# A change to a kernel

A Trainium2 kernel in raw Bass for eight cores. Each change is traced through the code before it is run; then its result is given, and at the end why.

## The inputs

From the reference program:

~~~python
kernel_name = 'mk_seq_postln_d1_jaxref_1024_e19dae'
def setup_inputs(seed: int = 0):
    np.random.seed(seed)
    _w = jnp.asarray
    def _L0_attn_setup():
        import jax, jax.numpy as jnp
        import numpy as np
        B, T, D, H = (4, 8192, 1024, 16)
        EPS = 1e-05
        key = jax.random.key(seed)
        ks = jax.random.split(key, 10)
        s = 1.0 / np.sqrt(D)
        return {'x': jax.random.normal(ks[0], (B, T, D), jnp.float32), 'Wq': jax.random.normal(ks[1], (D, D), jnp.float32) * s, 'bq': jax.random.normal(ks[2], (D,), jnp.float32) * 0.01, 'Wk': jax.random.normal(ks[3], (D, D), jnp.float32) * s, 'bk': jax.random.normal(ks[4], (D,), jnp.float32) * 0.01, 'Wv': jax.random.normal(ks[5], (D, D), jnp.float32) * s, 'bv': jax.random.normal(ks[6], (D,), jnp.float32) * 0.01, 'Wh': jax.random.normal(ks[7], (D, D), jnp.float32) * s, 'bh': jax.random.normal(ks[8], (D,), jnp.float32) * 0.01, 'gamma': jnp.ones((D,), jnp.float32), 'beta': jnp.zeros((D,), jnp.float32)}
    _L0_attn_in = _L0_attn_setup()
    def _L0_ffn_setup():
        import jax, jax.numpy as jnp
        import numpy as np
        EPS = 1e-05
        def _quantize(W):
            gamma = jnp.mean(jnp.abs(W))
            return jnp.clip(jnp.round(W / (gamma + EPS)), -1.0, 1.0)
        key = jax.random.key(seed)
        k_x, k_w1, k_b1, k_w2, k_b2 = jax.random.split(key, 5)
        n_embd = 1024
        d_ff = 4 * n_embd
        B, S = (4, 4096)
        bound1 = 1.0 / np.sqrt(n_embd)
        bound2 = 1.0 / np.sqrt(d_ff)
        x = jax.random.normal(k_x, (B, S, n_embd), dtype=jnp.float32)
        W1 = jax.random.uniform(k_w1, (d_ff, n_embd), jnp.float32, -bound1, bound1)
        b1 = jax.random.uniform(k_b1, (d_ff,), jnp.float32, -bound1, bound1)
        W2 = jax.random.uniform(k_w2, (n_embd, d_ff), jnp.float32, -bound2, bound2)
        b2 = jax.random.uniform(k_b2, (n_embd,), jnp.float32, -bound2, bound2)
        return {'x': x, 'W1': W1, 'b1': b1, 'W2': W2, 'b2': b2}
    _L0_ffn_in = _L0_ffn_setup()
    _d = {
        "L0_attn_x": _L0_attn_in["x"],
        "L0_attn_Wq": _L0_attn_in["Wq"],
        "L0_attn_bq": _L0_attn_in["bq"],
        "L0_attn_Wk": _L0_attn_in["Wk"],
        "L0_attn_bk": _L0_attn_in["bk"],
        "L0_attn_Wv": _L0_attn_in["Wv"],
        "L0_attn_bv": _L0_attn_in["bv"],
        "L0_attn_Wh": _L0_attn_in["Wh"],
        "L0_attn_bh": _L0_attn_in["bh"],
        "L0_attn_gamma": _L0_attn_in["gamma"],
        "L0_attn_beta": _L0_attn_in["beta"],
        "L0_ffn_W1": _L0_ffn_in["W1"],
        "L0_ffn_b1": _L0_ffn_in["b1"],
        "L0_ffn_W2": _L0_ffn_in["W2"],
        "L0_ffn_b2": _L0_ffn_in["b2"],
    }
    _x0 = _d["L0_attn_x"]
    _d["L0_attn_x"] = jax.random.normal(jax.random.fold_in(jax.random.key(seed), 1), (32, 2048, 1024), dtype=_x0.dtype)
    del _x0
    return _d
~~~

## The kernel

This version passes the check below. Parts that the changes do not touch are left out, as marked.

~~~python
import contextlib
import numpy as np
import concourse.bass as bass
import concourse.mybir as mybir
from concourse.bass_utils import run_bass_kernel_spmd
F32 = mybir.dt.float32
BF16 = mybir.dt.bfloat16
F16 = mybir.dt.float16
F8 = mybir.dt.float8e4
AF = mybir.ActivationFunctionType
ALU = mybir.AluOpType
AX = mybir.AxisListType
P = 128
D = 1024
# ... lines 15 to 17 left out
FF = 4096
FCN = FF // P
EPS = 1e-5
NG = 16
XS = 256.0
XFW = 14 * 512
NR = 2
QW = 17 * P
WNAMES = ("WkT", "WvT", "WqT", "WhT")
BIAS = ("bk", "bv", "bq", "bh")
def build_nc(B, T):
    TPB = T // P
    NT = B * TPB
    NP = NT // 2
# ... lines 32 to 37 stand in the diff
    ident_d = nc.dram_tensor("ident", [P, P], F32, kind="ExternalInput").ap()
    w_d = {}
    for nm, shp in [("WqT", [D, D]), ("bq", [D]), ("WkT", [D, D]), ("bk", [D]),
                    ("WvT", [D, D]), ("bv", [D]), ("WhT", [D, D]), ("bh", [D]),
                    ("gamma", [D]), ("beta", [D]),
                    ("W1T", [D, FF]), ("b1", [FF]), ("W2T", [FF, D]), ("b2", [D])]:
        w_d[nm] = nc.dram_tensor(nm, shp, F32, kind="ExternalInput").ap()
    out_d = nc.dram_tensor("out", [B, T, D], F32, kind="ExternalOutput").ap()
    x2_d = nc.dram_tensor("x2scr", [B, T, D], F32, kind="Internal").ap()
# ... lines 47 to 52 stand in the diff
        return dram[b, r:r + P, :]
    def w1_tile(t):
        return w_d["W1T"][(t // 4) * P:(t // 4 + 1) * P, (t % 4) * 1024:(t % 4 + 1) * 1024]
    def w2_tile(t):
        return w_d["W2T"][t * P:(t + 1) * P, :]
    with contextlib.ExitStack() as es:
        def place(at, tensors):
            made = []
            for name, shape, dt, size in tensors:
                made.append(nc.alloc_sbuf_tensor_at(name, [P] + shape, dt, offset=at))
                at += (size + 63) // 64 * 64
            assert at <= nc.sbuf_usable_end, at - nc.sbuf_usable_end
            return made, at
        base = (nc.sbuf_base + 63) // 64 * 64
        (id32, ones32, ones16, b1c, sm, st_r, st_b, st_e, bnst, mv, gcol, bt, gc, m6, m6r, sel), base = place(
            base, [
                ("id32", [P], F32, 512), ("ones32", [P], F32, 512), ("ones16", [P], BF16, 256),
                ("b1c", [FCN], F32, 128), ("sm", [152], F32, 608), ("st_r", [NT], F32, 4 * NT),
                ("st_b", [NT], F32, 4 * NT), ("st_e", [NT], F32, 4 * NT), ("bnst", [2, 12], F32, 96),
                ("mv", [2, 8], F32, 64), ("gcol", [2 * FCN], F32, 256),
                ("bt", [DC, 2], F32, 64), ("gc", [DC], F32, 32), ("m6", [6], F32, 24), ("m6r", [6], F32, 24),
                ("sel", [8], F32, 32)])
        (WF, aXT, BROW, HR, KB0, KB1, KB2, VB0, VB1, VB2, aT), abase = place(base, [
            ("WF", [2, 7, 2, 4, 512], BF16, 114688), ("aXT", [56, P], F16, 14336), ("BROW", [2, 1024], BF16, 4096),
            ("HR", [1024], BF16, 2048)] + [(f"KB{i}", [1024], F32, 4096) for i in range(3)]
            + [(f"VB{i}", [1024], F32, 4096) for i in range(3)] + [("aT", [512], F32, 2048)])
        KB, VB = (KB0, KB1, KB2), (VB0, VB1, VB2)
        (aSTG, XA, XB, EK0, EK1, V160, V161, AST, GW), _ = place(abase, [
            ("aSTG", [14, 512], F16, 14336), ("XA", [1024], F32, 4096), ("XB", [1024], F32, 4096),
            ("EK0", [2048], BF16, 4096), ("EK1", [2048], BF16, 4096), ("V160", [2048], BF16, 4096),
            ("V161", [2048], BF16, 4096), ("AST", [2, 1024], BF16, 4096), ("GW", [1024], F32, 4096)])
        EK, V16 = (EK0, EK1), (V160, V161)
        (WL0, WL1), _ = place(abase + 14336 + 8192, [("WL0", [2, 1024], F32, 8192), ("WL1", [2, 1024], F32, 8192)])
# ... lines 86 to 112 stand in the diff
        P_V = es.enter_context(nc.psum_tensor("P_V", [P, 1024], F32))
        P_A = es.enter_context(nc.psum_tensor("P_A", [P, 512], F32))
        P_SP = es.enter_context(nc.psum_tensor("P_SP", [P, 512], F32))
        P_T = es.enter_context(nc.psum_tensor("P_T", [P, 1024], F32))
        BX = (P_K[:, 0:512], P_V[:, 512:1024])
        BY = (P_K[:, 512:1024], P_A[:, :])
        BZ = (P_V[:, 0:512], P_SP[:, :])
        P_O = (P_K, P_V)
        X_P, Y_P, Z_P = (P_A, P_SP), P_T[:, 0:512], P_T[:, 512:1024]
        d_c0, d_c1, d_c2, d_b1 = sem("d_c0"), sem("d_c1"), sem("d_c2"), sem("d_b1")
# ... lines 123 to 129 stand in the diff
        d_out = (sem("d_out0"), sem("d_out1"))
        v_const, pe_br, v_brow = sem("v_const"), sem("pe_br"), sem("v_brow")
        s_ws, v_wcomb, s_whi, v_wf = sem("s_ws"), sem("v_wcomb"), sem("s_whi"), sem("v_wf")
        v_var, s_std, v_stat, s_xh = sem("v_var"), sem("s_std"), sem("v_stat"), sem("s_xh")
        v_acomb, s_ahi, v_alo = sem("v_acomb"), sem("s_ahi"), sem("v_alo")
        pe_2, pe_5, pe_7 = ((sem("pe_2a"), sem("pe_2b")), (sem("pe_5a"), sem("pe_5b")), (sem("pe_7a"), sem("pe_7b")))
        pe_3, pe_4 = (sem("pe_3a"), sem("pe_3b")), (sem("pe_4a"), sem("pe_4b"))
        pe_1, pe_6 = (sem("pe_1a"), sem("pe_1b")), (sem("pe_6a"), sem("pe_6b"))
        s_n1, s_n2, s_n3 = ((sem("s_n1a"), sem("s_n1b")), (sem("s_n2a"), sem("s_n2b")), (sem("s_n3a"), sem("s_n3b")))
        v_q11, v_q22 = (sem("v_q11a"), sem("v_q11b")), (sem("v_q22a"), sem("v_q22b"))
        v_q12, s_c21 = (sem("v_q12a"), sem("v_q12b")), (sem("s_c21a"), sem("s_c21b"))
        v_sub, s_exp, s_ehi, v_elo = sem("v_sub"), sem("s_exp"), sem("s_ehi"), sem("v_elo")
        v_vp, s_vhi, v_vlo, pe_a, v_asb = sem("v_vp"), sem("s_vhi"), sem("v_vlo"), sem("pe_a"), sem("v_asb")
# ... lines 143 to 150 stand in the diff
                                                           sem("pe_p7"), sem("pe_p3"), sem("pe_p4"))
        s_1, s_2, s_3, s_h1, s_h21, s_h22 = (sem("s_1"), sem("s_2"), sem("s_3"), sem("s_h1"), sem("s_h21"),
                                             sem("s_h22"))
        v_c11, v_c22, v_c12, v_ring, v_store = sem("v_c11"), sem("v_c22"), sem("v_c12"), sem("v_ring"), sem("v_store")
        pe_ring, pe_end, pe_most = sem("pe_ring"), sem("pe_end"), sem("pe_most")
        d_res, g_b2 = (sem("d_res0"), sem("d_res1")), sem("g_b2")
        v_r2, v_var3, s_std3, v_o = sem("v_r2"), sem("v_var3"), sem("s_std3"), sem("v_o")
# ... lines 158 to 160 left out
        GT0 = 112
        c128 = sm[:, 144:146]
        negc = sm[:, 146:148]
# ... lines 164 to 173 left out
        F_P1, F_P2, F_P3, F_P4, F_P5, F_P6, F_P7 = range(7)
        FORMS = (F_P5, F_P1, F_P6, F_P7, F_P3, F_P2, F_P4)
        FPOS = {F_P1: 0, F_P2: 1, F_P6: 2, F_P5: 3, F_P7: 4, F_P3: 5, F_P4: 6}
# ... lines 177 to 189 stand in the diff
                         allow_slow_non_contiguous=True).then_inc(d_c1, 16)
            sp.dma_start(out=bt[:, :, 0:1], in_=w_d["beta"].rearrange("(c p one) -> p c one", p=P, one=1),
                         allow_slow_non_contiguous=True).then_inc(d_c2, 16)
            sp.dma_start(out=b1c[:, :], in_=w_d["b1"].rearrange("(c p) -> p c", p=P),
# ... lines 194 to 205 left out
            def q_in(p, u):
                m = 2 * p + 1 - (1 - u)
                sp.wait_ge(d_qst[u], 16 * (p + 1))
                if m >= 2:
                    sp.wait_ge(pe_y, m - 1)
                sp.dma_start_transpose(out=QT[u][:, :, :], in_=q_d[m]).then_inc(d_qt[u], 16)
# ... lines 212 to 214 left out
            for n in range(2 * NP):
# ... lines 216 to 220 left out
                if ps == 1 and p >= 1:
                    q_in(p - 1, 0)
                if n + 1 < 2 * NP:
                    aforms_in(n + 1, 1)
# ... lines 225 to 263 stand in the diff
                    forms_out(2 * s + 3)
        def gpsimd_program(g):
            def x_in(q):
                if q >= 1:
                    g.wait_ge(v_alo, 7 * q)
                g.dma_start(out=XA[:, :], in_=rows(x_d, 2 * q)).then_inc(d_xa, 16)
# ... lines 270 to 290 left out
            for p in range(NP):
                for t in range(GPP * p, GPP * (p + 1)):
# ... lines 293 to 298 left out
                    if t == GPP * p and p >= 2 and (p - 1) % PPB == 0:
                        b = (p - 1) // PPB - 1
                        g.wait_ge(v_asb, b + 1)
                        g.dma_start(out=a_d[b], in_=AST[:, :, :].rearrange("p a b -> p (a b)")).then_inc(d_ast, 16)
            g.wait_ge(v_asb, B)
            g.dma_start(out=a_d[B - 1], in_=AST[:, :, :].rearrange("p a b -> p (a b)")).then_inc(d_ast, 16)
            bias_in(2)
            for i in range(8, 16):
                w_in(i)
# ... lines 308 to 327 stand in the diff
                        if m == 0:
                            g.wait_ge(v_wf, 7 * 16)
                            g.wait_ge(pe_br, 16)
                        if m >= 4:
                            g.wait_ge(d_x2st[m % 4], 16 * (m // 4))
# ... lines 333 to 345 stand in the diff
                if e >= 2:
                    g.wait_ge(d_out[e % 2], 16 * (e // 2))
                g.dma_start(out=RES[e % 2][:, :], in_=rows(x2_d, tile_of(s, hi, sub))).then_inc(d_res[e % 2], 16)
                g.wait_ge(d_res[e % 2], 16 * (e // 2 + 1))
                g.tensor_tensor(out=RES[e % 2][:, :], in0=RES[e % 2][:, :], in1=b2b[:, :],
                                op=ALU.add).then_inc(g_b2, 1)
                if e >= 1:
                    s1, hi1, sub1 = (e - 1) // 4, ((e - 1) // 2) % 2, (e - 1) % 2
# ... lines 354 to 360 left out
        def vector_program(v):
# ... lines 362 to 402 left out
            def aforms(q):
                xal, xah, xbl, xbh = XA[:, 0:512], XA[:, 512:1024], XB[:, 0:512], XB[:, 512:1024]
# ... lines 405 to 506 left out
            def copy_A(b):
# ... lines 508 to 510 left out
                for lo in range(2):
                    for e in range(2):
# ... lines 513 to 518 left out
                        else:
                            ins = v.scalar_tensor_tensor(out=dst[1], in0=src, scalar=1.0 / XS, in1=dst[0],
# ... lines 521 to 536 left out
            for p in range(NP + 1):
                live, prev, ahead = p < NP, p >= 1, p + 2 < NP
# ... lines 539 to 586 left out
            v.tensor_scalar(out=st_e[:, :], in0=st_e[:, :], scalar1=EPS, scalar2=None, op0=ALU.mult)
            v.tensor_tensor(out=hc16[:, 4, :], in0=st_r[:, :], in1=hc16[:, 3, :], op=ALU.subtract)
            v.scalar_tensor_tensor(out=hc16[:, 1, :], in0=st_b[:, :], scalar=-1.0, in1=hc16[:, 0, :],
                                   op0=ALU.mult, op1=ALU.subtract)
# ... lines 591 to 596 stand in the diff
                v.tensor_scalar(out=c_rcp(u), in0=c_rcp(u), scalar1=st_r[:, t:t + 1], scalar2=None, op0=ALU.mult)
                v.drain()
                v.tensor_tensor(out=heads(qb[:, :]), in0=heads(qb[:, :]), in1=per_head(c_rcp(u)),
                                op=ALU.mult).then_inc(v_qn, 1)
# ... lines 601 to 626 left out
            def z_end(p, u):
                v.wait_ge(s_std2, 2 * p + u + 1)
                v.reciprocal(out=mv[:, u, 3:4], in_=mv[:, u, 2:3])
# ... lines 630 to 635 stand in the diff
                if live:
                    c11(0, n)
                if prev:
# ... lines 639 to 647 left out
                if last:
                    z_end(p - 2, 0)
# ... lines 650 to 655 stand in the diff
                    c22(0, n)
                    c22(1, n)
# ... lines 658 to 664 left out
                if prev:
                    sm_qlo(p - 1, 1)
                    z_res(p - 1, 1)
# ... lines 668 to 710 stand in the diff
                        F_P3: xb[:, 512:1024], F_P2: xa[:, 512:1024], F_P4: xa[:, 512:1024]}[f]
# ... lines 712 to 719 stand in the diff
                    v.tensor_tensor(out=xa[:, 0:512], in0=xb[:, 512:1024], in1=T1B[:, :],
                                    op=ALU.subtract).then_inc(v_comb, 1)
                if f == F_P7:
                    v.tensor_tensor(out=xb[:, 0:512], in0=xb[:, 512:1024], in1=xb[:, 0:512],
                                    op=ALU.subtract).then_inc(v_comb, 1)
# ... lines 725 to 727 left out
            def form_lo(n, k):
                f = FORMS[k]
                v.wait_ge(s_fhi, 7 * n + k + 1)
                v.scalar_tensor_tensor(out=STG[:, 2 * f + 1, :], in0=form_src(f), scalar=XS,
                                       in1=STG[:, 2 * f, :], op0=ALU.mult, op1=ALU.subtract).then_inc(v_flo, 1)
                v.drain()
# ... lines 734 to 746 stand in the diff
                v.wait_ge(g_b2, e + 1)
                if hi == 0 and sub == 1:
                    v.wait_ge(pe_ring, NG * (s + 1))
                else:
                    v.wait_ge(pe_end, 3 * s + 1 + hi * (1 + sub))
                v.tensor_tensor(out=r[:, :], in0=r[:, :], in1=P_O[sub][:, :], op=ALU.add).then_inc(v_r2, 1)
# ... lines 753 to 809 left out
        def scalar_program(a):
# ... lines 811 to 906 left out
            for p in range(NP + 1):
                live, prev, ahead = p < NP, p >= 1, p + 2 < NP
# ... lines 909 to 956 left out
            def sqrt2(p, u):
                t = tile_no(p, u)
                a.wait_ge(v_var2, 2 * p + u + 1)
                a.activation(out=mv[:, u, 2:3], in_=mv[:, u, 1:2], func=AF.Sqrt, bias=st_e[:, t:t + 1],
                             scale=1.0).then_inc(s_std2, 1)
            def x2(p, u):
                m = 2 * p + u
# ... lines 964 to 969 stand in the diff
                if live:
                    keep1(0, NP + p)
                if prev:
# ... lines 973 to 993 left out
                if live:
                    c21(1, NP + p)
                if prev:
# ... lines 997 to 1018 stand in the diff
                    xp = X_P[n % 2]
                    hc = HC[:, n % 2, :, :]
# ... lines 1021 to 1023 left out
                    a.copy(out=SNAP[:, 0, :], in_=xp[:, 0:256]).then_inc(s_1, 1)
# ... lines 1025 to 1035 left out
                    a.activation(out=hc[:, 3, :], in_=hc[:, 3, :], func=AF.Relu, bias=b1c[:, NG + g:NG + g + 1],
                                 scale=1.0 / XS).then_inc(s_h22, 1)
# ... lines 1038 to 1040 left out
                    a.activation(out=hc[:, 2, :], in_=xp[:, 0:256], func=AF.Relu, bias=b1c[:, NG + g:NG + g + 1],
                                 scale=1.0 / XS).then_inc(s_h21, 1)
                    a.wait_ge(v_c12, n + 1)
                    a.activation(out=hc[:, 0:2, :], in_=hc[:, 0:2, :], func=AF.Relu, bias=b1c[:, g:g + 1],
                                 scale=1.0 / XS).then_inc(s_h1, 1)
                for e in range(4 * s, 4 * s + (4 if s == NSUP - 1 else 3)):
                    sqrt3(e)
        def tensor_program(pe):
            def bias_row(i):
# ... lines 1050 to 1056 left out
                for c in range(2):
                    for nh in range(2):
                        ins = pe.matmul(out=P_T[0:m, nh * 512:(nh + 1) * 512],
# ... lines 1060 to 1062 left out
                if kc == 3:
                    pe.wait_ge(d_br, 16 * (w + 1))
                    for nh in range(2):
                        ins = pe.matmul(out=P_T[0:m, nh * 512:(nh + 1) * 512],
# ... lines 1067 to 1073 left out
            def product(s, f, bank, start, stop):
                for kc in range(4):
                    for xp, wp in ((0, 0), (1, 0), (0, 1)):
                        ins = pe.matmul(out=bank, lhsT=aXT[:, (2 * FPOS[f] + xp) * 4 + kc, :],
# ... lines 1078 to 1080 left out
            def outer_A(p, u):
# ... lines 1082 to 1087 left out
                for h in range(H):
                    hp = (h % 2) * 64
                    for pi, (lo, ro) in enumerate(((0, 0), (1024, 0), (0, 1024))):
                        ins = pe.matmul(out=P_T[hp:hp + 64, (h // 2) * 64:(h // 2) * 64 + 64],
# ... lines 1092 to 1095 left out
                                        tile_position=(0, hp), skip_group_check=True)
                ins.then_inc(pe_a, 1)
            def q_times_A(p, u):
# ... lines 1099 to 1106 stand in the diff
                              rhs=HR[:, nh * 512:(nh + 1) * 512], start=True, stop=False, skip_group_check=True)
# ... lines 1108 to 1114 stand in the diff
            for i in range(8):
                bias_row(i)
            for n in range(2 * NP):
                ps, p = n // NP, n % NP
                if ps == 1 and p == 0:
                    outer_A(NP - 1, 0)
# ... lines 1121 to 1126 stand in the diff
                    biased = not (plain and s == 1)
                    if p == 0:
                        pe.wait_ge(v_wf, 28 * (2 * ps + s + 1))
                        pe.wait_ge(v_brow, 2 * ps + s + 1)
# ... lines 1131 to 1158 left out
                for s in range(2):
# ... lines 1160 to 1163 left out
                    product(s, F_P4, BX[s], False, True).then_inc(pe_4[s], 1)
                for s in range(2):
                    pe.wait_ge(v_q22[s], n + 1)
                    product(s, F_P3, BZ[s], False, True).then_inc(pe_3[s], 1)
                if not plain and p >= 1:
                    outer_A(p - 1, 1)
# ... lines 1170 to 1178 stand in the diff
                        ins = pe.matmul(out=out[:, 0:256], lhsT=W1F[:, f, kc, g * 128:(g + 1) * 128],
                                        rhs=XT[:, (2 * f + part) * 4 + kc, :],
                                        start=start and kc == 0 and part == 0,
                                        stop=stop and kc == 3 and part == 1, skip_group_check=True)
                ins.then_inc(done, 1)
            def second_lo(s, g, frm, to):
# ... lines 1185 to 1189 left out
                for m in range(frm, to):
# ... lines 1191 to 1193 left out
                    ins = pe.matmul(out=P_O[sub][:, nh * 512:(nh + 1) * 512],
# ... lines 1195 to 1202 left out
            def second_hi(s, sub, frm, to):
# ... lines 1204 to 1207 left out
                for m in range(frm, to):
                    g, ft, part, nh = m // 8, m // 4 % 2, m // 2 % 2, m % 2
                    ins = pe.matmul(out=P_O[sub][:, nh * 512:(nh + 1) * 512],
# ... lines 1211 to 1215 left out
                    if m == 95 and sub == 1:
                        ins.then_inc(pe_most, 1)
                    if m == 127:
                        ins.then_inc(pe_end, 1)
            def second(s, g, frm, to):
                if g >= 2:
# ... lines 1222 to 1234 stand in the diff
                    if n >= 1:
                        pe.wait_ge(v_c11, n)
                    product(F_P2, g, Y_P, True, True, pe_p2)
# ... lines 1238 to 1255 left out
        with nc.Block() as block:
            @block.sync
            def _(h):
                sync_program(h)
            @block.gpsimd
            def _(h):
                gpsimd_program(h)
            @block.vector
            def _(h):
                vector_program(h)
            @block.scalar
            def _(h):
                scalar_program(h)
            @block.tensor
            def _(h):
# ... lines 1271 to 1301 left out
~~~

## The check

Each version is built for the chip and then run in the instruction-level simulator with its race detector on. The run must end, and the outputs must be finite and agree with the reference within bounds. A version can fail by a data race, a semaphore race, a deadlock, NaN or inf, wrong values, a read of memory that it has not written, or a refusal by the build. The simulator fills memory that was never written with NaN and refuses most reads of bytes that still belong to an earlier tile. The race detector takes semaphore waits and drains, with what follows from them, as order. Queue order serves between TensorE's matmuls and transposes, except in the row-tile case below; on another engine it does not order a compute instruction's write after an earlier compute instruction's read, whatever the distance. It also counts as data races, when nothing orders them, two engines on one PSUM bank and 32-partition quadrant, reads included; two matmuls from different row tiles of one tiling mode into one bank and quadrant; and two Pool instructions in which different Q7 cores both read or both write the same 16 partitions, the cores being counted from each operand's start partition. A wait on an engine's compute instruction covers its earlier compute instructions. Most reads of SBUF or PSUM bytes last written under another tensor's name are refused, padding included.

## Change 1, to the kernel above

~~~diff
--- before.py
+++ after.py
@@ -32,6 +32,7 @@
     PPB = TPB // 2
     NSUP = NT // 4
     GPP = 2 * FCN // NP
+    QPP = FCN // NP
     assert T % 512 == 0 and 2 * FCN == GPP * NP
     nc = bass.Bass("TRN2", target_bir_lowering=False)
     x_d = nc.dram_tensor("x", [B, T, D], F32, kind="ExternalInput").ap()
@@ -47,6 +48,8 @@
     aform_d = nc.dram_tensor("aform", [NP, P, XFW], F16, kind="Internal").ap()
     xform_d = nc.dram_tensor("xform", [NT // 2, P, XFW], F16, kind="Internal").ap()
     a_d = nc.dram_tensor("ascr", [B, P, 2048], BF16, kind="Internal").ap()
+    w1f_d = nc.dram_tensor("w1fscr", [4, P, 7, 4, 512], F8, kind="Internal").ap()
+    w2q_d = nc.dram_tensor("w2qscr", [FCN, P, 1024], F8, kind="Internal").ap()
     q_d = nc.dram_tensor("qscr", [NT, P, QW], BF16, kind="Internal").ap()
     def rows(dram, i):
         b, r = i // TPB, (i % TPB) * P
@@ -86,27 +89,28 @@
         (WS0,), _ = place(abase - 2048 - 4096 * 6, [("WS0", [2, 1024], F32, 8192)])
         (WS1,), _ = place(abase - 2048 - 4096 * 3, [("WS1", [2, 1024], F32, 8192)])
         WL, WS = (WL0, WL1), (WS0, WS1)
-        (A0, A1, Q160, Q161, QT0, QT1, XR0, XR1, XR2, XR3, hc16), _ = place(abase, [
-            ("A0", [2, 1024], BF16, 4096), ("A1", [2, 1024], BF16, 4096), ("Q160", [QW], BF16, 2 * QW),
+        (A0, Q160, Q161, QT0, QT1, XR0, XR1, XR2, XR3, hc16, QI, QO), _ = place(abase, [
+            ("A0", [2, 1024], BF16, 4096), ("Q160", [QW], BF16, 2 * QW),
             ("Q161", [QW], BF16, 2 * QW), ("QT0", [QW // P, P], BF16, 2 * QW), ("QT1", [QW // P, P], BF16, 2 * QW)]
-            + [(f"XR{i}", [1024], F32, 4096) for i in range(4)] + [("hc16", [6, NT], BF16, 12 * NT)])
-        A_sb, Q16, QT, XR = (A0, A1), (Q160, Q161), (QT0, QT1), (XR0, XR1, XR2, XR3)
+            + [(f"XR{i}", [1024], F32, 4096) for i in range(4)] + [("hc16", [6, NT], BF16, 12 * NT),
+               ("QI", [2, 512], F32, 4096), ("QO", [8, 512], F8, 4096)])
+        (QLT,), _ = place(abase - 2048, [("QLT", [2, 512], BF16, 2048)])
+        Q16, QT, XR = (Q160, Q161), (QT0, QT1), (XR0, XR1, XR2, XR3)
         (BR,), _ = place(abase - 2048 - 4096 * 4, [("BR", [1024], F32, 4096)])
         (R16,), _ = place(abase - 2048 - 4096, [("R16", [2, 1024], BF16, 4096)])
-        (W1F, W2Q, HST, RING, XT, STG, XN0, XN1, RES0, RES1, SNAP, HC, T1B, b2b), _ = place(base, [
+        (W1F, W2Q, XT, STG, HST, RING, XN0, XN1, RES0, RES1, SNAP, HC, T1B, b2b), _ = place(base, [
             ("W1F", [7, 4, 2048], F8, 57344), ("W2Q", [FCN, 1024], F8, 32768),
+            ("XT", [56, 256], F16, 28672), ("STG", [14, 512], F16, 14336),
             ("HST", [NG, 2, 2, 256], BF16, 32768), ("RING", [NR, 2, 2, 256], BF16, NR * 2048),
-            ("XT", [56, 256], F16, 28672), ("STG", [14, 512], F16, 14336),
             ("XN0", [1024], F32, 4096), ("XN1", [1024], F32, 4096),
             ("RES0", [1024], F32, 4096), ("RES1", [1024], F32, 4096),
             ("SNAP", [3, 256], F32, 3072), ("HC", [2, 4, 256], F32, 8192),
             ("T1B", [512], F32, 2048), ("b2b", [1024], F32, 4096)])
         XN, RES = (XN0, XN1), (RES0, RES1)
-        qbase = base + 57344 + 32768
-        (QL0, QL1, QL2, QL3, QLT, QA21), _ = place(qbase, [
-            ("QL0", [2048], F32, 8192), ("QL1", [2048], F32, 8192), ("QL2", [2048], F32, 8192),
-            ("QL3", [2048], F32, 8192), ("QLT", [2, 2048], BF16, 8192), ("QA21", [2048], F8, 2048)])
-        QL = (QL0, QL1, QL2, QL3)
+        (STG1, IX0, IX1, IX2, IX3, IT), _ = place(base + 57344, [
+            ("STG1", [14, 512], F16, 14336)] + [(f"IX{i}", [1024], F32, 4096) for i in range(4)]
+            + [("IT", [512], F32, 2048)])
+        IX, ISTG = ((IX0, IX1), (IX2, IX3)), (STG, STG1)
         def sem(name):
             return es.enter_context(nc.semaphore(name))
         P_K = es.enter_context(nc.psum_tensor("P_K", [P, 1024], F32))
@@ -123,7 +127,7 @@
         d_xa, d_xb, d_gw, d_br = sem("d_xa"), sem("d_xb"), sem("d_gw"), sem("d_br")
         d_wl = (sem("d_wl0"), sem("d_wl1"))
         d_aform, d_axt = sem("d_aform"), (sem("d_axt0"), sem("d_axt1"), sem("d_axt2"))
-        d_ast, d_ald = sem("d_ast"), (sem("d_ald0"), sem("d_ald1"))
+        d_ast, d_ald = sem("d_ast"), sem("d_ald")
         d_xr = (sem("d_xr0"), sem("d_xr1"), sem("d_xr2"), sem("d_xr3"))
         d_qst, d_qt = (sem("d_qst0"), sem("d_qst1")), (sem("d_qt0"), sem("d_qt1"))
         d_x2st = (sem("d_x2st0"), sem("d_x2st1"), sem("d_x2st2"), sem("d_x2st3"))
@@ -143,8 +147,10 @@
         v_qn, pe_y, v_z0, v_zy = sem("v_qn"), sem("pe_y"), sem("v_z0"), sem("v_zy")
         v_var2, s_std2, v_fin, s_x2 = sem("v_var2"), sem("s_std2"), sem("v_fin"), sem("s_x2")
         s_gabs, v_gs, v_hc = sem("s_gabs"), sem("v_gs"), sem("v_hc")
-        pe_gt, v_q, d_b2 = sem("pe_gt"), sem("v_q"), sem("d_b2")
-        d_q = (sem("d_q0"), sem("d_q1"), sem("d_q2"), sem("d_q3"))
+        pe_gt, v_thr, d_b2 = sem("pe_gt"), sem("v_thr"), sem("d_b2")
+        d_qi, v_qi, v_qo, d_qo = sem("d_qi"), sem("v_qi"), sem("v_qo"), sem("d_qo")
+        d_w1 = (sem("d_w10"), sem("d_w11"), sem("d_w12"), sem("d_w13"))
+        d_w2, d_form1, d_ix = sem("d_w2"), sem("d_form1"), (sem("d_ix0"), sem("d_ix1"))
         d_xn, d_form, d_xt = (sem("d_xn0"), sem("d_xn1")), sem("d_form"), (sem("d_xt0"), sem("d_xt1"))
         v_comb, s_fhi, v_flo = sem("v_comb"), sem("s_fhi"), sem("v_flo")
         pe_p1, pe_p2, pe_p6, pe_p5, pe_p7, pe_p3, pe_p4 = (sem("pe_p1"), sem("pe_p2"), sem("pe_p6"), sem("pe_p5"),
@@ -177,13 +183,15 @@
         XGRP = ((0, 2), (2, 5), (5, 7))
         def tile_of(s, hi, sub):
             return 4 * s + 2 * sub + hi
-        def quant_load(n):
-            if n < 16:
-                k, i = n // 4, n % 4
-                return w_d["W1T"][(k + 4 * (i // 2)) * P:(k + 4 * (i // 2) + 1) * P,
-                                  (i % 2) * 2048:(i % 2 + 1) * 2048]
-            c = 2 * (n - 16)
-            return w_d["W2T"][c * P:(c + 2) * P, :].rearrange("(c p) d -> p c d", p=P)
+        def quant_src(t):
+            j, r = t // 4, t % 4
+            if r < 2:
+                k, cc = j // 4 + 4 * r, j % 4
+                return w_d["W1T"][k * P:(k + 1) * P, :].rearrange("p (h c) -> p h c", h=2)[
+                    :, :, cc * 512:(cc + 1) * 512]
+            return w_d["W2T"][(2 * j + r - 2) * P:(2 * j + r - 1) * P, :].rearrange("p (h c) -> p h c", h=2)
+        def quant_stores(t):
+            return 3 * (t // 4) + max(t % 4 - 1, 0)
         def sync_program(sp):
             sp.dma_start(out=id32[:], in_=ident_d).then_inc(d_c0, 16)
             sp.dma_start(out=gc[:, :], in_=w_d["gamma"].rearrange("(c p) -> p c", p=P),
@@ -225,39 +233,53 @@
                     aforms_in(n + 1, 2)
                 if ps == 1 and p >= 1:
                     q_in(p - 1, 1)
-            for u in range(2):
-                q_in(NP - 1, u)
-            for i in range(4):
-                sp.wait_ge(d_x2st[i], 16 * (NT // 4))
-            for n in range(32):
-                if n >= 4:
-                    sp.wait_ge(v_q, n - 3)
-                dst = QL[n % 4][:, :] if n < 16 else QL[n % 4][:, :].rearrange("p (c d) -> p c d", c=2)
-                sp.dma_start(out=dst, in_=quant_load(n)).then_inc(d_q[n % 4], 16)
-            sp.wait_ge(v_q, 32)
-            sp.dma_start(out=b2b[:, :], in_=w_d["b2"].unsqueeze(0).broadcast_to([P, D])).then_inc(d_b2, 16)
             def tokens_in(n):
-                if n >= 1:
+                if n >= 2:
                     sp.wait_ge(v_flo, 7 * n)
                 for u in range(2):
-                    sp.dma_start(out=XN[u][:, :], in_=rows(x2_d, 2 * n + u)).then_inc(d_xn[u], 16)
+                    dst = IX[n][u] if n < 2 else XN[u]
+                    sp.dma_start(out=dst[:, :], in_=rows(x2_d, 2 * n + u)).then_inc((d_ix if n == 1 else d_xn)[u], 16)
             def forms_out(n):
                 sp.wait_ge(v_flo, 7 * (n + 1))
-                sp.dma_start(out=xform_d[n], in_=STG[:, :, :].rearrange("p a b -> p (a b)")).then_inc(d_form, 16)
+                stg = ISTG[n] if n < 2 else STG
+                sp.dma_start(out=xform_d[n], in_=stg[:, :, :].rearrange("p a b -> p (a b)")).then_inc(
+                    d_form1 if n == 1 else d_form, 16)
             def forms_in(s):
                 for u in range(2):
-                    sp.wait_ge(d_form, 16 * (2 * s + u + 1))
+                    if s == 0:
+                        sp.wait_ge((d_form, d_form1)[u], 16)
+                    else:
+                        sp.wait_ge(d_form, 16 * (2 * s + u))
                     if u == 0 and s >= 1:
                         sp.wait_ge(pe_p4, NG * s)
                     sp.dma_start_transpose(out=XT[:, :, u * 128:(u + 1) * 128],
                                            in_=xform_d[2 * s + u]).then_inc(d_xt[u], 16)
-            for n in range(2):
-                tokens_in(n)
-                forms_out(n)
+            for sl in range(2):
+                sp.wait_ge(pe_3[sl], 2 * NP)
+                sp.wait_ge(pe_4[sl], 2 * NP)
+            for i in range(4):
+                sp.wait_ge(d_x2st[i], 16)
+            tokens_in(0)
+            tokens_in(1)
+            sp.wait_ge(d_qo, 16 * quant_stores(2 * FCN))
+            for cc in range(4):
+                sp.dma_start(out=W1F[:, :, :, cc * 512:(cc + 1) * 512], in_=w1f_d[cc]).then_inc(d_w1[cc], 16)
+            for u in range(2):
+                q_in(NP - 1, u)
+            forms_out(0)
+            forms_out(1)
+            forms_in(0)
+            for c in range(4):
+                sp.dma_start(out=W2Q[:, 8 * c:8 * c + 8, :],
+                             in_=w2q_d[8 * c:8 * c + 8].rearrange("c p d -> p c d")).then_inc(d_w2, 16)
+            for i in range(4):
+                sp.wait_ge(d_x2st[i], 16 * (NT // 4))
+            sp.dma_start(out=b2b[:, :], in_=w_d["b2"].unsqueeze(0).broadcast_to([P, D])).then_inc(d_b2, 16)
             for s in range(NSUP):
                 if s + 1 < NSUP:
                     tokens_in(2 * s + 2)
-                forms_in(s)
+                if s >= 1:
+                    forms_in(s)
                 if s + 1 < NSUP:
                     forms_out(2 * s + 2)
                     tokens_in(2 * s + 3)
@@ -308,20 +330,39 @@
                 if i == 13:
                     bias_in(3)
             def a_in(b):
-                if b >= 2:
-                    g.wait_ge(pe_y, TPB * (b - 1))
-                g.dma_start(out=A_sb[b % 2][:, :, :].rearrange("p a b -> p (a b)"),
-                            in_=a_d[b]).then_inc(d_ald[b % 2], 16)
+                if b >= 1:
+                    g.wait_ge(pe_y, TPB * b)
+                g.dma_start(out=A0[:, :, :].rearrange("p a b -> p (a b)"), in_=a_d[b]).then_inc(d_ald, 16)
+            def quant_in(t):
+                if t >= 1:
+                    g.wait_ge(v_qi, t)
+                g.dma_start(out=QI[:, :, :], in_=quant_src(t)).then_inc(d_qi, 16)
+            def quant_out(t):
+                j, r = t // 4, t % 4
+                if r >= 1:
+                    g.wait_ge(v_qo, quant_stores(t) + 1)
+                if r == 1:
+                    g.dma_start(out=w1f_d[j % 4][:, :, j // 4, :], in_=QO[:, 0:7, :]).then_inc(d_qo, 16)
+                if r >= 2:
+                    g.dma_start(out=w2q_d[2 * j + r - 2].rearrange("p (h c) -> p h c", h=2),
+                                in_=QO[:, 2 * r - 4:2 * r - 2, :]).then_inc(d_qo, 16)
+            def quant_step(t):
+                quant_out(t)
+                if t + 1 < 2 * FCN:
+                    quant_in(t + 1)
             def x2_out(p, u):
                 m = 2 * p + u
                 g.wait_ge(s_x2, m + 1)
                 g.dma_start(out=rows(x2_d, tile_no(p, u)), in_=XR[m % 4][:, :]).then_inc(d_x2st[m % 4], 16)
             g.wait_ge(d_ast, 16 * B)
-            for b in range(min(2, B)):
-                a_in(b)
+            g.wait_ge(s_ws, 16)
+            g.wait_ge(pe_br, 16)
+            g.wait_ge(s_gabs, 2 * FCN)
+            a_in(0)
+            quant_in(0)
             for p in range(NP + 2):
-                if p >= 2 and (p - 2) % PPB == 0 and p - 2 >= PPB and (p - 2) // PPB + 1 < B:
-                    a_in((p - 2) // PPB + 1)
+                if p >= 2 + PPB and (p - 2) % PPB == 0 and (p - 2) // PPB < B:
+                    a_in((p - 2) // PPB)
                 if 1 <= p <= NP:
                     for u in range(2):
                         m = 2 * (p - 1) + u
@@ -333,13 +374,18 @@
                         g.dma_start(out=XR[m % 4][:, :], in_=rows(x_d, tile_no(p - 1, u))).then_inc(d_xr[m % 4], 16)
                 if p >= 2:
                     x2_out(p - 2, 0)
+                if p < NP:
+                    for t in range(2 * QPP * p, 2 * QPP * p + QPP):
+                        quant_step(t)
                 if 1 <= p <= NP:
                     for u in range(2):
                         g.wait_ge(v_elo, 2 * (NP + p - 1) + u + 1)
                         g.dma_start(out=q_d[2 * (p - 1) + u], in_=Q16[u][:, :]).then_inc(d_qst[u], 16)
+                if p < NP:
+                    for t in range(2 * QPP * p + QPP, 2 * QPP * (p + 1)):
+                        quant_step(t)
                 if p >= 2:
                     x2_out(p - 2, 1)
-            g.wait_ge(v_q, 32)
             g.wait_ge(d_b2, 16)
             for e in range(NT):
                 s, hi, sub = e // 4, (e // 2) % 2, e % 2
@@ -591,6 +637,49 @@
             v.tensor_copy(out=hc16[:, 5, :], in_=hc16[:, 3, :])
             v.tensor_copy(out=hc16[:, 2, :], in_=hc16[:, 0, :]).then_inc(v_hc, 1)
             v.drain()
+            v.wait_ge(s_gabs, 2 * FCN)
+            for w in range(2):
+                ins = v.reduce_sum(out=sm[:, GT0 + w:GT0 + w + 1], in_=gcol[:, w * FCN:(w + 1) * FCN], axis=AX.X)
+            ins.then_inc(v_gs, 1)
+            v.wait_ge(pe_gt, 1)
+            v.tensor_scalar(out=c128, in0=P_T[:, 0:2], scalar1=0.5 / (FF * D), scalar2=0.5 * EPS,
+                            op0=ALU.mult, op1=ALU.add).then_inc(v_thr, 1)
+            v.drain()
+            v.tensor_scalar(out=negc, in0=c128, scalar1=-1.0, scalar2=None, op0=ALU.mult)
+            v.drain()
+            def ternary(dst, h, w):
+                v.tensor_scalar(out=QLT[:, h, :], in0=QI[:, h, :], scalar1=negc[:, w:w + 1], scalar2=None,
+                                op0=ALU.is_lt)
+                v.drain()
+                return v.scalar_tensor_tensor(out=dst, in0=QI[:, h, :], scalar=c128[:, w:w + 1], in1=QLT[:, h, :],
+                                              op0=ALU.is_gt, op1=ALU.subtract, saturate=False)
+            def quant(t):
+                r = t % 4
+                v.wait_ge(d_qi, 16 * (t + 1))
+                if r != 1:
+                    v.wait_ge(d_qo, 16 * quant_stores(t))
+                if r == 0:
+                    ternary(QO[:, F_P1, :], 0, 0)
+                    ternary(QO[:, 7, :], 1, 0).then_inc(v_qi, 1)
+                if r == 1:
+                    a11, a12, a21, a22 = QO[:, F_P1, :], QO[:, F_P2, :], QO[:, 7, :], QO[:, F_P4, :]
+                    ternary(a12, 0, 0)
+                    ternary(a22, 1, 0).then_inc(v_qi, 1)
+                    v.drain()
+                    v.tensor_tensor(out=QO[:, F_P5, :], in0=a21, in1=a22, op=ALU.add, saturate=False)
+                    v.tensor_tensor(out=QO[:, F_P7, :], in0=a11, in1=a21, op=ALU.subtract, saturate=False)
+                    v.drain()
+                    v.tensor_tensor(out=QO[:, F_P6, :], in0=QO[:, F_P5, :], in1=a11, op=ALU.subtract, saturate=False)
+                    v.drain()
+                    v.tensor_tensor(out=QO[:, F_P3, :], in0=a12, in1=QO[:, F_P6, :], op=ALU.subtract, saturate=False)
+                    v.drain()
+                    v.engine_nop().then_inc(v_qo, 1)
+                if r >= 2:
+                    ternary(QO[:, 2 * r - 4, :], 0, 1)
+                    ternary(QO[:, 2 * r - 3, :], 1, 1).then_inc(v_qi, 1)
+                    v.drain()
+                    v.engine_nop().then_inc(v_qo, 1)
+                v.drain()
             def sm_q(p, u):
                 qb = buf(KB, NP + p, u)
                 t = tile_no(p, u)
@@ -630,6 +719,32 @@
                 v.drain()
                 v.scalar_tensor_tensor(out=mv[:, u, 4:5], in0=mv[:, u, 0:1], scalar=-1.0, in1=mv[:, u, 3:4],
                                        op0=ALU.mult, op1=ALU.mult).then_inc(v_fin, 1)
+            def first_lo(i, k, f, src):
+                v.wait_ge(s_fhi, 7 * i + k + 1)
+                v.scalar_tensor_tensor(out=ISTG[i][:, 2 * f + 1, :], in0=src, scalar=XS, in1=ISTG[i][:, 2 * f, :],
+                                       op0=ALU.mult, op1=ALU.subtract).then_inc(v_flo, 1)
+            def first_forms(i):
+                xa, xb = IX[i]
+                xal, xah, xbl, xbh = xa[:, 0:512], xa[:, 512:1024], xb[:, 0:512], xb[:, 512:1024]
+                for u in range(2):
+                    v.wait_ge((d_xn, d_ix)[i][u], 16)
+                v.tensor_tensor(out=IT[:, :], in0=xbl, in1=xal, op=ALU.subtract).then_inc(v_comb, 1)
+                v.drain()
+                v.tensor_tensor(out=xbl, in0=xbh, in1=xbl, op=ALU.subtract).then_inc(v_comb, 1)
+                v.drain()
+                first_lo(i, 0, F_P5, IT[:, :])
+                first_lo(i, 1, F_P1, xal)
+                v.drain()
+                v.tensor_tensor(out=xal, in0=xbh, in1=IT[:, :], op=ALU.subtract).then_inc(v_comb, 1)
+                first_lo(i, 2, F_P7, xbl)
+                first_lo(i, 3, F_P2, xah)
+                v.drain()
+                v.tensor_tensor(out=xah, in0=xah, in1=xal, op=ALU.subtract).then_inc(v_comb, 1)
+                first_lo(i, 4, F_P3, xbh)
+                first_lo(i, 5, F_P6, xal)
+                v.drain()
+                first_lo(i, 6, F_P4, xah)
+                v.drain()
             for p in range(NP + 2):
                 live, prev, last = p < NP, 1 <= p <= NP, p >= 2
                 n = NP + p
@@ -650,6 +765,10 @@
                 if prev:
                     sm_qlo(p - 1, 0)
                     z_res(p - 1, 0)
+                if live:
+                    for t in range(2 * QPP * p, 2 * QPP * p + QPP):
+                        quant(t)
+                if prev:
                     sm_max(n - 1, 1)
                     sm_sub(n - 1, 1)
                 if live:
@@ -668,43 +787,12 @@
                 if live:
                     c12(0, n)
                     c12(1, n)
-                v.drain()
-            v.wait_ge(s_gabs, 2 * FCN)
-            for w in range(2):
-                ins = v.reduce_sum(out=sm[:, GT0 + w:GT0 + w + 1], in_=gcol[:, w * FCN:(w + 1) * FCN], axis=AX.X)
-            ins.then_inc(v_gs, 1)
-            v.drain()
-            v.wait_ge(pe_gt, 1)
-            v.tensor_scalar(out=c128, in0=P_SP[:, 0:2], scalar1=0.5 / (FF * D), scalar2=0.5 * EPS,
-                            op0=ALU.mult, op1=ALU.add)
-            v.drain()
-            v.tensor_scalar(out=negc, in0=c128, scalar1=-1.0, scalar2=None, op0=ALU.mult)
-            v.drain()
-            def ternary(n, wi, dst):
-                v.wait_ge(d_q[n % 4], 16 * (n // 4 + 1))
-                v.tensor_scalar(out=QLT[:, n % 2, :], in0=QL[n % 4][:, :], scalar1=negc[:, wi:wi + 1], scalar2=None,
-                                op0=ALU.is_lt)
-                v.drain()
-                v.scalar_tensor_tensor(out=dst, in0=QL[n % 4][:, :], scalar=c128[:, wi:wi + 1], in1=QLT[:, n % 2, :],
-                                       op0=ALU.is_gt, op1=ALU.subtract, saturate=False).then_inc(v_q, 1)
-            for k in range(4):
-                a11, a12, a22 = W1F[:, F_P1, k, :], W1F[:, F_P2, k, :], W1F[:, F_P4, k, :]
-                s4, s1, s2, s3 = W1F[:, F_P3, k, :], W1F[:, F_P5, k, :], W1F[:, F_P6, k, :], W1F[:, F_P7, k, :]
-                ternary(4 * k, 0, a11)
-                ternary(4 * k + 1, 0, QA21[:, :])
-                ternary(4 * k + 2, 0, a12)
-                ternary(4 * k + 3, 0, a22)
-                v.drain()
-                v.tensor_tensor(out=s1, in0=QA21[:, :], in1=a22, op=ALU.add, saturate=False)
-                v.tensor_tensor(out=s3, in0=a11, in1=QA21[:, :], op=ALU.subtract, saturate=False)
-                v.drain()
-                v.tensor_tensor(out=s2, in0=s1, in1=a11, op=ALU.subtract, saturate=False)
-                v.drain()
-                v.tensor_tensor(out=s4, in0=a12, in1=s2, op=ALU.subtract, saturate=False)
-            for n in range(16, 32):
-                c = 2 * (n - 16)
-                ternary(n, 1, W2Q[:, c:c + 2, :].rearrange("p c d -> p (c d)"))
-            v.drain()
+                    for t in range(2 * QPP * p + QPP, 2 * QPP * (p + 1)):
+                        quant(t)
+                v.drain()
+                if p == NP - 1:
+                    for i in range(2):
+                        first_forms(i)
             xa, xb = XN0, XN1
             def form_src(f):
                 return {F_P5: T1B[:, :], F_P1: xa[:, 0:512], F_P6: xa[:, 0:512], F_P7: xb[:, 0:512],
@@ -712,8 +800,8 @@
             def combine(n, k):
                 f = FORMS[k]
                 if f == F_P5:
-                    v.wait_ge(d_xn[0], 16 * (n + 1))
-                    v.wait_ge(d_xn[1], 16 * (n + 1))
+                    v.wait_ge(d_xn[0], 16 * n)
+                    v.wait_ge(d_xn[1], 16 * n)
                     v.tensor_tensor(out=T1B[:, :], in0=xb[:, 0:512], in1=xa[:, 0:512],
                                     op=ALU.subtract).then_inc(v_comb, 1)
                 if f == F_P6:
@@ -734,13 +822,10 @@
             def make_form(n, k):
                 if k >= 1:
                     form_lo(n, k - 1)
-                elif n >= 1:
-                    v.wait_ge(d_form, 16 * n)
+                else:
+                    v.wait_ge(d_form, 16 * (n - 1))
                 if k < 7:
                     combine(n, k)
-            for n in range(2):
-                for k in range(8):
-                    make_form(n, k)
             def finish_sum(e):
                 s, hi, sub = e // 4, (e // 2) % 2, e % 2
                 r = RES[e % 2]
@@ -964,6 +1049,13 @@
                 a.wait_ge(v_fin, m + 1)
                 a.activation(out=XR[m % 4][:, :], in_=XR[m % 4][:, :], func=AF.Identity, bias=mv[:, u, 4:5],
                              scale=mv[:, u, 3:4]).then_inc(s_x2, 1)
+            def first_hi(i):
+                xa, xb = IX[i]
+                xal, xah, xbl, xbh = xa[:, 0:512], xa[:, 512:1024], xb[:, 0:512], xb[:, 512:1024]
+                for f, src, sums in ((F_P5, IT[:, :], 1), (F_P1, xal, 1), (F_P7, xbl, 2), (F_P2, xah, 2),
+                                     (F_P3, xbh, 2), (F_P6, xal, 3), (F_P4, xah, 4)):
+                    a.wait_ge(v_comb, 4 * i + sums)
+                    a.activation(out=ISTG[i][:, 2 * f, :], in_=src, func=AF.Copy, scale=XS).then_inc(s_fhi, 1)
             a.wait_ge(v_hc, 1)
             for p in range(NP + 2):
                 live, prev, last = p < NP, 1 <= p <= NP, p >= 2
@@ -997,22 +1089,22 @@
                     q_hi(p - 1, 1)
                 if last:
                     x2(p - 2, 1)
+                if p == NP - 1:
+                    for i in range(2):
+                        first_hi(i)
             def form_hi(n, k):
                 f = FORMS[k]
                 src = {F_P5: T1B[:, :], F_P1: XN0[:, 0:512], F_P6: XN0[:, 0:512], F_P7: XN1[:, 0:512],
                        F_P3: XN1[:, 512:1024], F_P2: XN0[:, 512:1024], F_P4: XN0[:, 512:1024]}[f]
                 a.wait_ge(v_comb, 4 * n + (1, 1, 2, 3, 3, 3, 4)[k])
-                if k == 0 and n >= 1:
-                    a.wait_ge(d_form, 16 * n)
+                if k == 0:
+                    a.wait_ge(d_form, 16 * (n - 1))
                 a.activation(out=STG[:, 2 * f, :], in_=src, func=AF.Copy, scale=XS).then_inc(s_fhi, 1)
             def sqrt3(e):
                 a.wait_ge(v_var3, e + 1)
                 a.activation(out=mv[:, e % 2, 2:3], in_=mv[:, e % 2, 1:2], func=AF.Sqrt, bias=epsc,
                              scale=1.0).then_inc(s_std3, 1)
             a.wait_ge(d_b1, 16)
-            for n in range(2):
-                for k in range(7):
-                    form_hi(n, k)
             for s in range(NSUP):
                 for g in range(NG):
                     n = s * NG + g
@@ -1099,8 +1191,10 @@
                 m = 2 * p + u
                 b = p // PPB
                 pe.wait_ge(d_qt[u], 16 * (p + 1))
-                pe.wait_ge(d_ald[b % 2], 16 * (b // 2 + 1))
-                if m >= 1:
+                pe.wait_ge(d_ald, 16 * (b + 1))
+                if m == 0:
+                    pe.wait_ge(v_thr, 1)
+                else:
                     pe.wait_ge(v_zy, m)
                 for nh in range(2):
                     pe.matmul(out=P_T[:, nh * 512:(nh + 1) * 512], lhsT=QT[u][:, 16, :],
@@ -1108,7 +1202,7 @@
                 for c in range(DC):
                     for lo, ro in ((0, 0), (1, 0), (0, 1)):
                         ins = pe.matmul(out=P_T[:, c * 128:(c + 1) * 128], lhsT=QT[u][:, 8 * lo + c, :],
-                                        rhs=A_sb[b % 2][:, ro, c * 128:c * 128 + 128],
+                                        rhs=A0[:, ro, c * 128:c * 128 + 128],
                                         start=False, stop=c % 4 == 3 and ro == 1, skip_group_check=True)
                 ins.then_inc(pe_y, 1)
             pe.wait_ge(v_const, 1)
@@ -1121,6 +1215,10 @@
                     outer_A(NP - 1, 1)
                     for i in range(8, 16):
                         bias_row(i)
+                    pe.wait_ge(v_gs, 1)
+                    pe.wait_ge(v_brow, 4)
+                    pe.matmul(out=P_T[:, 0:2], lhsT=ones32[:, :], rhs=sm[:, GT0:GT0 + 2], start=True,
+                              stop=True).then_inc(pe_gt, 1)
                 plain = ps == 1
                 pe.wait_ge(d_axt[0], 16 * (n + 1))
                 for s in range(2):
@@ -1170,9 +1268,6 @@
             for p in (NP - 2, NP - 1):
                 for u in range(2):
                     q_times_A(p, u)
-            pe.wait_ge(v_gs, 1)
-            pe.matmul(out=P_SP[:, 0:2], lhsT=ones32[:, :], rhs=sm[:, GT0:GT0 + 2], start=True,
-                      stop=True).then_inc(pe_gt, 1)
             def product(f, g, out, start, stop, done):
                 for kc in range(4):
                     for part in range(2):
@@ -1222,13 +1317,17 @@
                     second_lo(s, g - 2, frm, to)
                 elif s >= 1:
                     second_hi(s - 1, 1, 96 + 16 * g + frm, 96 + 16 * g + to)
-            pe.wait_ge(v_q, 32)
+            pe.wait_ge(v_zy, NT)
             for s in range(NSUP):
                 for u in range(2):
                     pe.wait_ge(d_xt[u], 16 * (s + 1))
                 for g in range(NG):
                     n = s * NG + g
                     xp = X_P[n % 2]
+                    if s == 0 and g % 4 == 0:
+                        pe.wait_ge(d_w1[g // 4], 16)
+                    if n == 2:
+                        pe.wait_ge(d_w2, 16 * 4)
                     if n >= 2:
                         pe.wait_ge(s_h21, n - 1)
                     product(F_P1, g, xp, True, False, pe_p1)
~~~

### Trace

**Step 1. Hunks in order.** With eight cores, B = 4 and T = 2048 per core: TPB 16, PPB 8, NT 64, NP 32, GPP 2, and new QPP 1.
- DRAM scratch `w1f_d` and `w2q_d` is added.
- Phase-2 layout: A1 goes; Q16, QT, XR and hc16 move down; `QI`, `QO` and `QLT` are added.
- Phase-3 layout: XT and STG move before HST; `STG1`, `IX`, `IT` lie over W2Q; QL0–3 and QA21 go.
- Semaphores: one `d_ald`; new `v_thr`, `d_qi`, `v_qi`, `v_qo`, `d_qo`, `d_w1`, `d_w2`, `d_form1`, `d_ix`; `v_q` and `d_q` go.
- Sync: quantisation loads go; W1F and W2Q come from DRAM; the full `d_x2st` wait moves late.
- Pool: quantisation DMAs run inside the p loop; A0 is single-buffered.
- Vector and Scalar: thresholds come before phase 2, `quant` inside it, `first_forms`/`first_hi` at p = 31.
- TensorE: the threshold matmul goes to P_T; `pe.wait_ge(v_zy, NT)` replaces `v_q`.

**Step 2. Space.** `abase` = base + 114688 + 14336 + 4096 + 2048 + 24576 + 2048 = base + 161792. The new phase-2 set, relative to abase: A0 0, Q160 4096, Q161 8448, QT0 12800, QT1 17152, XR0 21504, XR1 25600, XR2 29696, XR3 33792, hc16 37888, QI 38656, QO 42752, end 46848. The unchanged phase-1 set ends at 14336 + 8·4096 = 47104, so the new one fits inside it.

**Step 3. Do QI and QO land on live bytes?** QI covers the tails of V161 and WL1 and most of AST. Pool waits `d_ast`, `s_ws` 16 and `pe_br` 16 first. QO covers GW, and Vector waits `s_gabs` 64. QLT sits on aT, a phase-1 temporary. hc16 now lies on the WL1 tail; Vector's order there against the last bias rows falls in left-out lines.

**Step 4. Quantisation handshake.** `quant_stores` for t = 0..4 gives 0, 0, 1, 2, 3.
- t = 1: Pool waits `v_qo` 1, stores seven forms, `d_qo` 16.
- t = 2: Vector waits `d_qo` 16 before overwriting slots 0 and 1.
- t = 4: it waits 48.
- t = 63: Pool waits `v_qo` 48; Sync waits 768 = 16·48.

One load is in flight at a time, since `quant_in(t)` waits `v_qi` t. Could the loops lock? `quant(2p)` needs only loads and stores issued by Pool at p−1. `quant(2p+1)` needs `quant_step(2p)`, behind `x2_out(p-2,0)`, whose `z_end(p-2,0)` precedes it on Vector. No cycle appears.

**Step 5. Values.** r = 0 yields a11 and a21 from rows k; r = 1 yields a12 and a22 from rows k+4, matching the old quadrants. The combinations a21+a22, a11−a21, s1−a11 and a12−s2 are the old ones, with drains between. `w1f_d[j % 4][:, :, j // 4, :]` matches the W1F load by cc.

**Step 6. Thresholds.** The matmul into P_T waits `v_brow` 4, so the bias rows are read out. Product m = 0 waits `v_thr`, after Vector's P_T read. The Trainium skill limits a VectorE instruction to one PSUM tensor input; here there is one.

**Step 7. A0.** At p = 10 Pool waits `pe_y` 16, already implied by `x2_out(7,1)`. `d_ald` 32 then gates product pair 8.

**Step 8. First forms.** Sync waits `pe_3` and `pe_4` 64 on both slots before IX and W1F overwrite WF. STG covers aXT and BROW, also free then. `v_comb` runs 1..4 and 5..8; every overwrite of xal or xah follows the `s_fhi` wait for Scalar's read plus a drain. Counts continue: form 2 waits `d_xn` 32 and `d_form` 16; `forms_in(1)` waits 32 and 48. W2Q is loaded after `d_form1` and `v_flo` 14, so STG1, IX and IT are finished.

**Step 9. What went with the removed block?** Formerly Sync waited all `d_x2st` before the quantisation loads, and TensorE's `v_q` 32 passed that on to all of phase 3. Now the wait stands after `forms_in(0)` and the W2Q loads. Which phase-3 buffers cover XR? SNAP is at base + 57344 + 32768 + 28672 + 14336 + 32768 + 4096 + 8192 + 8192 = base + 186368, or abase + 24576. `SNAP[:, 0, :]` is 24576..25600, exactly the last KiB of XR0. HC, 27648..35840, covers XR1, XR2 and part of XR3.

**Step 10. Is the last XR0 store ordered before the SNAP write?** m = 60 is stored from XR0 by `g.dma_start(out=rows(x2_d, tile_no(p, u)), in_=XR[m % 4][:, :]).then_inc(d_x2st[m % 4], 16)`, bringing `d_x2st[0]` to 256. Pool's largest wait on that semaphore is 16·(60//4) = 240. Only Sync's final wait reaches 256.

The printed path to `a.copy(out=SNAP[:, 0, :], in_=xp[:, 0:256])` at n = 0 is P1, which needs `v_zy` 64, `d_xt` 16 and `d_w1[0]` 16. `v_zy` says that Vector has read P_T. `d_xt` follows `q_in(31)`, whose `d_qst` shows at most that the m = 60 store was issued. The `d_w1` loads are earlier still. `d_w2` is waited only at n = 2, and its DMAs also precede the final wait.

The Trainium skill says the completion semaphore is the ordering available for a DMA; queue position is no substitute. Scalar's own x2 precedes the store and does not cover its read.

**Step 11. Could another line close it?** `tokens_in(2)` follows the final wait, so a Scalar `form_hi(2, 0)` ahead of the copy would inherit that order through `d_xn` and `v_comb`. Its call site is left out, as are the three lines before the copy. The printed lines give no such edge. HC at n = 0 meets the m = 61 and 62 stores in the same way.

**Step 12. Other phase-3 overlays.** RING covers most of Q160, whose last store is waited by `q_in` through `d_qst`. XN and b2b are written after the full wait. HST over HR and A0 follows TensorE's own earlier reads.

**Step 13. Weighing.** Handshakes, values and space hold where printed. The exposed place is the write of SNAP and HC over XR while the final x2 stores may still read it, after the wait that ordered them moved behind the inputs of the first group. The forecast is a data race, tempered by the left-out `form_hi` call.

Verdict before the run: it fails with a data race (chance of passing: 39 in 100).

### Result

The version failed with a data race.

~~~text
RaceCondition: Single-core race (core 0)
WRITE(HC_109) without proper synchronization with prior op READ(XR1_89) that updates d_x2st1 to 256, but this WRITE only waited on d_x2st1 >= 240. The prior op is SDMA packets on SWDGE queue 0 (qPoolDynamic) engines 0,1,2,3,4,5,6,7,8,9,10,11,12,13,14,15 (#473 on engine 0).
Prior Instruction I-2025 :  PL DMACopy out=[dt.float32@x2scr_set+7864320:[[1024, 128], [1, 1024]]] in=[dt.float32@XR1_89_set:[[1024, 128], [1, 1024]]] queue=qPoolDynamic mode=Copy oob_is_err=True cce_op=AluOpType.bypass single_packet=False ant_dge_precooked=False  update:S[d_x2st1]+=16
Current Instruction I-9219 : DVE TensorTensor out=[dt.float32@HC_109_set:[[2048, 128], [1, 256]]] in=[dt.float32@P_T_set:[[1024, 128], [1, 256]], dt.float32@SNAP_108_set:[[768, 128], [1, 256]]] op=AluOpType.add  update:S[v_c11]++1
~~~

## Trying a fix

Steps 9 and 11 found this fault: HC lies over XR1 to XR3, and the Vector write before `v_c11` knows `d_x2st1` only at 240 while the m = 61 store brings it to 256. TensorE must pass on all four final counts, as `v_q` once did.

~~~diff
--- before.py
+++ after.py
@@ -1319,4 +1319,6 @@
                     second_hi(s - 1, 1, 96 + 16 * g + frm, 96 + 16 * g + to)
             pe.wait_ge(v_zy, NT)
+            for i in range(4):
+                pe.wait_ge(d_x2st[i], 16 * (NT // 4))
             for s in range(NSUP):
                 for u in range(2):
~~~

Every write of SNAP and HC uses a TensorE product, so waits for 256 on all four semaphores before the first product put the last XR reads ahead of them. The stores need only phase-2 work, which TensorE has finished issuing, so no cycle arises. The Sync loads keep their early place. The remaining risk is a fault that this race hid, in a later overlay or in the left-out form calls. Chance of passing: 80 in 100.

The patched version passed the check.

The run confirms that the four waits close the race; the patched version was not run on a chip. The patch cures the fault and keeps the early Sync loads, but holds TensorE's first product until the last x2 stores have landed, where a wait ahead of the first write of HC, and of the rows of SNAP that lie over XR1, would do; the lines that write those rows are left out. "TensorE must pass on all four final counts" is false: `d_x2st[0]` is not needed, since the later m = 62 store to `q_d` already covers the read of XR0. By the same ring order the m = 63 store, the last and of the same shape, covers the reads of XR1 and XR2, so `d_x2st[3]` at 256 would serve for all.

## Why change 1 failed

The Trainium skill (DMA: Bandwidth & Descriptors) says that only the full count of a DMA's completion semaphore shows that all its data has landed; an earlier store's count says nothing of the last one. Before the change Sync's full wait preceded the quantisation loads, and `pe.wait_ge(v_q, 32)` carried it to phase 3.

A chip could be harmed too (not run): a late store would send HC values into `x2_d`.

The trace in hindsight. The forecast of the trace was right. Its decisive point was the last increment against the last but one, but step 10 led with the wrong pair, SNAP over XR0, and is false in "shows at most that the m = 60 store was issued". Within one ring a later write comes after an earlier read, and Pool issues the m = 62 store to `q_d` after the m = 60 store, so the `d_qst[0]` wait in `q_in(31, 0)` covers that read. The m = 61 store comes after both stores to `q_d` and has no such cover; step 11 had named it.

Step 3 is false in "QO covers GW": QO, 42752 to 46848, takes AST's last 256 bytes and GW's first 3840 of 4096. Step 9 is false in "covers XR1": HC takes only 27648 to 29696 of it. Step 8 is false in the same way in "STG covers aXT and BROW": STG starts at base + 118784 and takes all of BROW but only the last 10240 of aXT's 14336 bytes, and XT takes the first 4096.

Step 11 rested on left-out lines; the result shows that no hidden `form_hi` or `combine` call ordered the HC write that the message names. The hc16 doubt of step 3 is not named by the message, and the patched version passed with that layout unchanged.

To carry over. When a change moves a completion wait later in a kernel whose phases overlay one SBUF region, list in bytes what the next phase writes over the DMA's source, and check that each such write still inherits the last increment, not the last but one, or the completion of a later DMA on the same rings.
